# A change to a kernel

A Trainium2 kernel in raw Bass. Each change is traced through the code before it is run; then its result is given, and at the end why.

## The inputs

From the reference program:

~~~python
kernel_name = 'mk_gnn_resnorm_d4_gnn_r32_61b624'
~~~

The reference program's inputs, by name, type and shape:

~~~text
x: float32 [3125, 64]
src: int32 [100000]
dst: int32 [100000]
edge_attr_64: float32 [100000, 64]
edge_type_8: int32 [100000]
L0_gnn_W_self: float32 [64, 64]
L0_gnn_b_self: float32 [64]
L0_gnn_W: float32 [8, 64, 64]
L0_gnn_att_src: float32 [8, 64]
L0_gnn_att_dst: float32 [8, 64]
L0_gnn_bias: float32 [8, 64]
L1_gnn_weight1: float32 [64, 64]
L1_gnn_weight2: float32 [64, 64]
L2_gnn_W_msg: float32 [3, 64, 64]
L2_gnn_W_self: float32 [3, 64, 64]
L2_gnn_b: float32 [3, 64]
L3_gnn_u: float32 [16, 32]
L3_gnn_W1: float32 [128, 128]
L3_gnn_b1: float32 [128]
L3_gnn_W2: float32 [128, 128]
L3_gnn_b2: float32 [128]
L3_gnn_Wa: float32 [128, 224]
L3_gnn_ba: float32 [128]
L3_gnn_Wb: float32 [64, 128]
L3_gnn_bb: float32 [64]
~~~

## The kernel

This version passes the check below. Parts that the changes do not touch are left out, as marked.

~~~python
from contextlib import ExitStack
import concourse.bass as bass
from concourse import mybir
from concourse.alu_op_type import AluOpType as ALU
ACT = mybir.ActivationFunctionType
AX = mybir.AxisListType.X
F32 = mybir.dt.float32
BF16 = mybir.dt.bfloat16
F16 = mybir.dt.float16
I32 = mybir.dt.int32
U32 = mybir.dt.uint32
P = 128
N = 3125
E = 100000
D = 64
R = 8
H = 128
DU = 32
NT = -(-N // P)
NP = NT * P
PAD_NODE = -(-N // 16) * 16
EC = -(-E // P)
EP = EC * P
GN = P // R
NG = PAD_NODE // GN + 1
GW = 208
B = 8
NB0 = -(-((E + (NG - 1) * (P - 1)) // P + -(-(EP - E) // P)) // (2 * B)) * 2
NB3 = -(-(EC + NT + 1) // (2 * B)) * 2
NV = P * B
CR = (EP + P) // (20 * P) * P
MW = 7
RW = MW + D
TW = D + 2
SPARE = NP
NACC = 4
BIG = float(2.0 ** 100)
SLOPE = 0.2
EPS = 1e-5
CW = 512
# ... lines 41 to 52 stand in the diff
    def __init__(self, eng, sem):
        self.eng, self.sem, self.n = eng, sem, 0
# ... lines 55 to 70 left out
def constants(nc, k):
    with Stage(nc) as c:
# ... lines 73 to 75 left out
        def _(pool):
# ... lines 77 to 83 left out
            nc.gpsimd.iota(k.iota_wide[:], [[1, AW]], base=0, channel_multiplier=0,
# ... lines 85 to 88 left out
                           allow_small_or_imprecise_dtypes=True)
# ... lines 90 to 101 stand in the diff
            nc.gpsimd.affine_select(out=k.tri[:], in_=k.ones_f[:], compare_op=ALU.is_ge, fill=0.0, base=0,
# ... lines 103 to 114 left out
def edge_keys(nc, k):
    with Stage(nc) as c:
        def sb(name, shape, dt=F32):
            return c.enter_context(nc.sbuf_tensor(name, shape, dt))
        def sem(name):
            return c.semaphore(name)
# ... lines 121 to 125 left out
        src_f = sb("src_f", [P, EC])
# ... lines 127 to 130 left out
        low = sb("low", [P, 98 * 8])
        high_hot = sb("high_hot", [P, 98 * 8, 16], BF16)
        low_hot = sb("low_hot", [P, 98 * 8, 16], BF16)
        rec = sb("rec", [P, EC, MW])
        pair = sb("pair", [P, P])
        fold = sb("fold", [P, 16])
        count = sb("count", [16, 16])
        unsorted = sb("unsorted", [P, 1])
        pad_rec = sb("pad_rec", [P, MW])
        hist = c.enter_context(nc.psum_tensor("hist", [P, P], F32))
        folded = c.enter_context(nc.psum_tensor("folded", [P, 512], F32))
        loaded, key_step, hot_ready, hist_ready = sem("loaded"), sem("key_step"), sem("hot_ready"), sem("hist_ready")
        pair_ready, fold_ready, count_ready, rec_ready = (sem("pair_ready"), sem("fold_ready"), sem("count_ready"),
                                                          sem("rec_ready"))
        rec_written, count_written, unsorted_ready = sem("rec_written"), sem("count_written"), sem("unsorted_ready")
        fold_const = sem("fold_const")
        pad_step = sem("pad_step")
        block = c.enter_context(nc.Block())
        @block.sync
        def _(sp):
            sp.dma_start(dst_i[:], k.dst[0:EP].rearrange("(p j) -> p j", p=P)).then_inc(loaded, 16)
            sp.dma_start(src_i[:], k.src[0:EP].rearrange("(p j) -> p j", p=P)).then_inc(loaded, 16)
            sp.dma_start(type_i[:], k.type[0:EP].rearrange("(p j) -> p j", p=P)).then_inc(loaded, 16)
# ... lines 154 to 160 stand in the diff
            sp.wait_ge(rec_written, 32)
            sp.wait_ge(count_written, 16)
        @block.gpsimd
        def _(pool):
            step = Steps(pool, pad_step)
# ... lines 166 to 171 stand in the diff
                pool.wait_ge(fold_const, j)
                nc.gpsimd.tensor_add(fold[:], fold[:], k.ident[:, 16 * j:16 * j + 16]).then_inc(fold_const, 1)
        @block.vector
        def _(dve):
            step = Steps(dve, key_step)
# ... lines 177 to 181 left out
            v.memset(high[:, EC:], -1.0).then_inc(key_step, 1)
            step.n += 1
            step(v.tensor_copy(high[:, 0:EC], tmp_i[:]))
            v.memset(low[:, EC:], -1.0).then_inc(key_step, 1)
# ... lines 186 to 193 left out
            v.tensor_copy(src_f[:], src_i[:]).then_inc(key_step, 1)
            v.tensor_copy(dst_f[:], dst_i[:]).then_inc(key_step, 1)
            v.tensor_copy(next_f[:], next_i[:]).then_inc(key_step, 1)
            step.n += 3
            step(v.tensor_copy(type_f[:], type_i[:]))
            v.scalar_tensor_tensor(rec[:, :, 0].bitcast(U32), src_f[:], float(R), type_f[:], ALU.mult,
                                   ALU.add).then_inc(key_step, 1)
            v.scalar_tensor_tensor(rec[:, :, 1], dst_f[:], float(R), type_f[:], ALU.mult,
                                   ALU.add).then_inc(key_step, 1)
            v.tensor_copy(rec[:, :, 2], src_f[:]).then_inc(key_step, 1)
            v.tensor_copy(rec[:, :, 3], dst_f[:]).then_inc(key_step, 1)
            v.tensor_single_scalar(tmp_i[:], src_i[:], 7, ALU.arith_shift_right).then_inc(key_step, 1)
# ... lines 206 to 212 stand in the diff
                                   ALU.add).then_inc(rec_ready, 1)
# ... lines 214 to 222 left out
            v.tensor_reduce(count[:], folded[0:16, 0:P].rearrange("a (j b) -> a b j", b=16), AX,
                            ALU.add).then_inc(count_ready, 1)
# ... lines 225 to 244 left out
def schedule(nc, k):
    with Stage(nc) as c:
        def sb(name, shape, dt=F32):
            return c.enter_context(nc.sbuf_tensor(name, shape, dt))
        def sem(name):
            return c.semaphore(name)
# ... lines 251 to 337 left out
def node_tables(nc, k):
    with Stage(nc) as c:
        def sb(name, shape, dt=F32):
            return c.enter_context(nc.sbuf_tensor(name, shape, dt))
        def sem(name):
            return c.semaphore(name)
# ... lines 344 to 350 left out
        group_b = sb("group_b", [P, NV])
        prev_b = sb("prev_b", [P, NV])
        visit_hot = sb("visit_hot", [100, 2, NV])
        tile_f = sb("tile_f", [P, NV])
# ... lines 355 to 361 stand in the diff
        v_ps = c.enter_context(nc.psum_tensor("v_ps", [P, 4, CW], F32))
# ... lines 363 to 370 left out
        def _(sp):
# ... lines 372 to 375 left out
            sp.dma_start(group_b[:], k.visit_f[0, 1:1 + NV].partition_broadcast(P)).then_inc(v_loaded, 16)
# ... lines 377 to 427 left out
        def _(dve):
# ... lines 429 to 434 left out
            for t in range(NT):
# ... lines 436 to 439 left out
                v.tensor_copy(rows[:, t % 2, :, D + 1:TW],
                              s_ps[:, t % 2, 0:R].unsqueeze(2)).then_inc(s_copied, 1)
            dve.wait_ge(v_loaded, 16 * 7)
            step(v.tensor_copy(over_row[:], k.start_row[:, :, 2]))
            step(v.tensor_scalar(over_row[:], over_row[:], float(SLOTS - 1), None, ALU.is_lt))
# ... lines 445 to 448 left out
            for a in range(2):
# ... lines 450 to 456 stand in the diff
            dve.wait_ge(by_visit_copied, 1)
# ... lines 458 to 460 left out
            step(v.tensor_tensor(dst_rest[:], k.dst_v[:], k.dst_parts[:, 0], ALU.subtract))
            step(v.tensor_copy(k.dst_parts[:, 1], dst_rest[:]))
            step(v.tensor_tensor(k.dst_parts[:, 2], dst_rest[:], k.dst_parts[:, 1], ALU.subtract))
            dve.wait_ge(by_visit_copied, 2)
def group_records(nc, k):
    with Stage(nc) as c:
        def sb(name, shape, dt=F32):
            return c.enter_context(nc.sbuf_tensor(f"gr_{name}", shape, dt))
        def sem(name):
            return c.semaphore(f"gr_{name}")
# ... lines 471 to 479 left out
        rec = sb("rec", [P, RW])
        before = c.enter_context(nc.psum_tensor("gr_before", [P, CW], F32))
# ... lines 482 to 563 left out
        self.eng, self.sem, self.base, self.n = eng, sem, 0, 0
# ... lines 565 to 571 left out
    def step(self, ins):
        self(ins)
        self.wait()
class Turn:
# ... lines 576 to 585 left out
    def has(self, d):
        return self.it is not None or 0 <= self.o + d < NB0
    def after(self, d):
        return self.o >= d
# ... lines 590 to 598 left out
def attention(nc, k):
    with Stage(nc) as c:
        def sb(name, shape, dt=F32):
            return c.enter_context(nc.sbuf_tensor(f"at_{name}", shape, dt))
        def ps(name, shape, dt=F32):
            return c.enter_context(nc.psum_tensor(name, shape, dt))
        def sem(name):
# ... lines 606 to 619 stand in the diff
        run = sb("run", [P, 2, B + 1])
# ... lines 621 to 632 left out
        masked = ps("masked", [P, B, P])
# ... lines 634 to 640 stand in the diff
        parts_step = sem("parts_step")
        hot_ready, far_ready, masked_ready, top_ready = (sem("hot_ready"), sem("far_ready"), sem("masked_ready"),
                                                            sem("top_ready"))
        hit_ready, hit_t_ready, fade_asked, fade_ready = (sem("hit_ready"), sem("hit_t_ready"), sem("fade_asked"),
                                                          sem("fade_ready"))
        pick_ready, picked_ready, zed_taken, weight_asked = (sem("pick_ready"), sem("picked_ready"), sem("zed_taken"),
# ... lines 647 to 654 stand in the diff
        iota_high = sb("iota_high", [P, NT])
# ... lines 656 to 658 left out
        def _(sp):
            def load(n, d):
# ... lines 661 to 668 left out
                for u in range(B):
                    sp.dma_start(rec[:, s, u, :], k.meta[bass.ds(offs[u], P), :]).then_inc(rec_loaded[s], 16)
# ... lines 671 to 677 left out
            def step(n):
                if n.has(4):
                    load(n, 4)
                if n.it is not None and n.o == RING:
                    records(n.it, CR)
            for o in range(4):
                load(Turn(o), 0)
# ... lines 685 to 696 stand in the diff
        def _(pool):
            def step(n):
                if not n.has(0):
                    return
                s = n.o % RING
                pool.wait_ge(rec_loaded[s], (n.round(0) + 1) * (16 * B))
                if n.after(RING):
                    pool.wait_ge(hw_ready, n(1, 1 - RING))
                pool.sem_inc(passed, 1)
                for u in range(B):
                    pool.indirect_dma_start(hs[:, s, u, :], None, k.table,
                                            bass.IndirectOffsetOnAxis(rec[:, s, u, 0:1].bitcast(U32), 0)
                                            ).then_inc(gathered[s], 16)
# ... lines 710 to 713 left out
        def _(act):
            a = nc.scalar
            def turned(n, d, h):
                s, half = (n.o + d) % 2, slice(4 * h, 4 * h + 4)
                act.wait_ge(masked_ready, n(2, 2 * d + h + 1))
                if h == 0 and n.after(2 - d):
                    act.wait_ge(picked_ready, n(1, d - 1))
                a.activation(hit_t[:, s, half], masked[:, half], ACT.Identity, bias=k.ones_f[:, 0:1],
                             scale=1.0 / BIG).then_inc(hit_t_ready, 1)
            def hits(n, h):
                s, half = n.o % 2, slice(4 * h, 4 * h + 4)
                if h == 0:
                    act.wait_ge(far_ready, n(1, 1))
                    if n.after(2):
                        act.wait_ge(sums_ready, n(1, -1))
                a.activation(hit[:, s, half], far[:, s, half], ACT.Identity, bias=k.ones_f[:, 0:1],
                             scale=1.0 / BIG).then_inc(hit_ready, 1)
            def keep(n, d, i):
# ... lines 732 to 738 stand in the diff
                              ).then_inc(count_written[(n.o + d) % 2], 16)
            def step(n):
                if n.has(1):
                    keep(n, 1, 0)
                    keep(n, 1, 1)
                if n.has(-1):
                    act.wait_ge(weight_asked, n(1))
                    a.activation(weight[:, (n.o + 1) % 2], lz[:, (n.o + 1) % 2], ACT.Exp).then_inc(weight_ready, 1)
                if n.has(1):
                    keep(n, 1, 2)
                if n.has(0):
                    hits(n, 0)
                if n.has(1):
                    keep(n, 1, 3)
                if n.has(0):
                    act.wait_ge(fade_asked, n(1, 1))
                    a.activation(fade[:, n.o % 3], fade_in[:, n.o % 2], ACT.Exp).then_inc(fade_ready, 1)
                if n.has(1):
                    keep(n, 1, 4)
                if n.has(0):
                    hits(n, 1)
                if n.has(1):
                    keep(n, 1, 5)
                    turned(n, 1, 0)
                    keep(n, 1, 6)
                    turned(n, 1, 1)
                    keep(n, 1, 7)
                    store(n, 1)
            turns(act, -1, step)
        @block.tensor
        def _(pe):
            def scores(n, d, h):
                if h == 0:
                    pe.wait_ge(far_ready, n(1, d + 1))
                    if n.after(1 - d):
                        pe.wait_ge(top_ready, n(1, d))
# ... lines 775 to 798 stand in the diff
                    pe.wait_ge(hw_ready, n(1, d + 1))
                    pe.wait_ge(hit_ready, n(2, 2 * d + 2))
                    if n.after(1 - d):
# ... lines 802 to 807 left out
            def carries(n, d):
                s, past = (n.o + d) % 2, (n.o + d + 1) % 2
                _, at = nc.values_load_multi_w_load_instructions(
                    k.start_row[0:1, bass.ds(n(1, d), 1), 0:2].rearrange("a p c -> a (p c)"),
                    engines=[mybir.EngineType.PE], min_val=0, max_val=B,
# ... lines 813 to 828 stand in the diff
                    carries(n, 1)
                    pe.wait_ge(hot_ready, n(1, 2))
                    counts(n, 1, 0)
                if n.has(-2):
                    gather_sums(n, -2, 0)
                if n.has(1):
                    counts(n, 1, 1)
                if n.has(-2):
                    gather_sums(n, -2, 1)
                if n.has(1):
                    counts(n, 1, 2)
                    scores(n, 1, 0)
# ... lines 841 to 859 stand in the diff
                if n.after(1 - d) or u:
# ... lines 861 to 864 left out
            def step(n):
                here, back, next2, past = n.has(0), n.has(-1), n.has(2), n.has(-2)
                s, w = n.o % 2, (n.o + 1) % 2
                vis = bass.ds(n(B), B) if here else None
                if here:
                    dve.wait_ge(masked_ready, n(2, 2))
                    dve.wait_ge(hit_t_ready, n(2, 2))
                    v.tensor_reduce(top[:, s], masked[:], AX, ALU.max).then_inc(top_ready, 1)
                    v.tensor_copy(pick[:, s, 0:3], k.dst_parts[:, :, vis]).then_inc(best_step, 1)
# ... lines 874 to 891 stand in the diff
                    dve.wait_ge(zed_taken, n(1))
                    v.tensor_tensor(zed[:, w], hs[:, (n.o - 1) % RING, :, D + 1], drawn[:, w, :, 0], ALU.add).then_inc(zed_step, 1)
                if here:
# ... lines 895 to 903 left out
                if back:
                    dve.wait_ge(zed_step, n(3, -1))
                    v.tensor_tensor(zed[:, w], zed[:, w], drawn[:, w, :, 1], ALU.subtract).then_inc(zed_step, 1)
# ... lines 907 to 913 left out
                if here:
# ... lines 915 to 918 left out
                    v.tensor_tensor(best_rest[:, s], best[:, s], pick[:, s, 3], ALU.subtract).then_inc(parts_step, 1)
# ... lines 920 to 922 left out
                if next2:
                    m, q = n.o % 2, (n.o + 2) % RING
# ... lines 925 to 962 stand in the diff
                        min_val=0, max_val=NG, skip_runtime_bounds_check_because="clamped to the spare group")[1]
                    dve.wait_ge(sums_ready, n(1, -1))
                    dve.wait_ge(fade_ready, n(1, -1))
                for u in range(B):
# ... lines 967 to 972 left out
                    if back and u == 3:
                        dve.wait_ge(weight_ready, n(1))
                        v.tensor_tensor(hw[:, w], hs[:, (n.o - 1) % RING],
                                        weight[:, w].unsqueeze(2).to_broadcast([P, B, TW]), ALU.mult).then_inc(hw_ready, 1)
            v.memset(k.zero_f[:], 0.0).then_inc(run_start, 1)
# ... lines 978 to 986 stand in the diff
            dve.wait_ge(acc_step, NB0 * B)
            dve.wait_ge(deg_added, NB0)
def finish_attention(nc, k):
    with Stage(nc) as c:
        def sb(name, shape, dt=F32):
            return c.enter_context(nc.sbuf_tensor(name, shape, dt))
        def sem(name):
            return c.semaphore(name)
# ... lines 995 to 1063 left out
def layernorm(nc, k, name, x_t=None, out=None, ahead=()):
    with Stage(nc) as c:
        def sb(n, shape, dt=F32):
            return c.enter_context(nc.sbuf_tensor(f"{name}_{n}", shape, dt))
        def sem(n):
            return c.semaphore(f"{name}_{n}")
# ... lines 1070 to 1074 left out
        ln_step, var_ready, std_ready, normed, turned_ready, stored = (sem("step"), sem("var_ready"), sem("std_ready"),
                                                                       sem("normed"), sem("turned_ready"), sem("stored"))
# ... lines 1077 to 1134 left out
def load_chunk(nc, k, sp, q):
    for g in [-1, *range(0, groups_of_chunk(q), 8)]:
        a, b = q * CG + g + 8, 1 if g < 0 else 8
        _, at = nc.values_load_multi_w_load_instructions(
# ... lines 1139 to 1145 stand in the diff
    order = list(order)
    degree = layer == 0
    fresh, taken = (AHEAD, 0) if degree else (HELD, HELD)
    with Stage(nc) as c:
        def sb(n, shape, dt=F32):
            return c.enter_context(nc.sbuf_tensor(f"{name}_{n}", shape, dt))
        def sem(n):
            return c.semaphore(f"{name}_{n}")
        S = 5
        M = D + 1 if degree else D
        rest = sb("rest", [P, NT, D])
        parts = sb("parts", [P, NT, 4, D], BF16)
        extra = sb("extra", [P, AW], F16)
# ... lines 1159 to 1167 left out
        step_sem, deg_asked, root_ready = sem("step"), sem("deg_asked"), sem("root_ready")
        own_ready = sem("own_ready")
        extra_loaded, extra_ready, extra_added, skipped = (sem("extra_loaded"), sem("extra_ready"), sem("extra_added"),
# ... lines 1171 to 1183 left out
        def _(sp):
            for i, q in enumerate(order):
                if i >= fresh:
                    if i >= HELD:
                        sp.wait_ge(used, i - HELD + 1)
                    load_chunk(nc, k, sp, q)
            def more(i, first):
                at = nc.values_load_multi_w_load_instructions(
                    k.start_row[0:1, bass.ds(i, 1), 2], engines=[mybir.EngineType.SP],
# ... lines 1193 to 1199 stand in the diff
                    more(i, False)
# ... lines 1201 to 1203 left out
        def _(pe):
            def chunk_sums(i, q):
# ... lines 1206 to 1216 left out
                for t in range(NT):
                    if i == 0 and t % S == 0:
                        pe.wait_ge(v_ready, t // S + 1)
                    near = k.chunk[:, q % HELD, 1:1 + wide[1], t * GN:(t + 1) * GN]
# ... lines 1221 to 1241 left out
            def more(i, first):
# ... lines 1243 to 1246 left out
                for t in range(NT):
                    near = extra[:, t * GN:(t + 1) * GN]
# ... lines 1249 to 1287 left out
        def _(dve):
# ... lines 1289 to 1310 left out
            def own(q):
                dve.wait_ge(k.chunk_loaded[q % HELD], due[q])
                for g in range(groups_of_chunk(q), 0, -1):
                    at = k.chunk[:, q % HELD, g, :]
# ... lines 1315 to 1330 left out
            def more(i, first):
# ... lines 1332 to 1337 left out
                at = k.agg_t[0:M, bass.ds(col, GN)]
# ... lines 1339 to 1353 left out
        def sb(n, shape, dt=F32):
            return c.enter_context(nc.sbuf_tensor(f"deg_{n}", shape, dt))
        def sem(n):
            return c.semaphore(f"deg_{n}")
# ... lines 1358 to 1423 left out
def linear_layer(nc, k, i):
    last = i == 2
    with Stage(nc) as c:
        def sb(n, shape, dt=F32):
            return c.enter_context(nc.sbuf_tensor(f"lin{i}_{n}", shape, dt))
        def sem(n):
            return c.semaphore(f"lin{i}_{n}")
# ... lines 1431 to 1478 left out
def edge_tables(nc, k):
    with Stage(nc) as c:
        def sb(n, shape, dt=F32):
            return c.enter_context(nc.sbuf_tensor(f"et_{n}", shape, dt))
        def sem(n):
            return c.semaphore(f"et_{n}")
# ... lines 1485 to 1489 left out
        b2_sum = sb("b2_sum", [3, H])
# ... lines 1491 to 1507 left out
        def _(dve):
# ... lines 1509 to 1511 left out
            for q in range(7):
# ... lines 1513 to 1519 left out
                step(v.tensor_tensor(k.y[:, t0:t1, 2], rest[:, q % 2, 0:w], k.y[:, t0:t1, 1], ALU.subtract))
            dve.wait_ge(loaded, 80)
            step(v.tensor_copy(b2_part[:, 0], b2[:]))
            step(v.tensor_tensor(b2_rest[:], b2[:], b2_part[:, 0], ALU.subtract))
            step(v.tensor_copy(b2_part[:, 1], b2_rest[:]))
            step(v.tensor_tensor(b2_part[:, 2], b2_rest[:], b2_part[:, 1], ALU.subtract))
# ... lines 1526 to 1532 stand in the diff
        def sb(n, shape, dt=F32):
            return c.enter_context(nc.sbuf_tensor(f"el_{n}", shape, dt))
        def ps(n, shape, dt=F32):
            return c.enter_context(nc.psum_tensor(f"el_{n}", shape, dt))
        def sem(n):
            return c.semaphore(f"el_{n}")
        rec = sb("rec", [P, 2, B, D])
        pair = sb("pair", [P, 2, B, 2])
        ends = sb("ends", [P, 2, B, 2])
        near = sb("near", [P, 2, B])
        miss = sb("miss", [P, 2, B, P], BF16)
        hit_t = sb("hit_t", [P, 2, B, P], BF16)
        low = sb("low", [P, 2, B])
# ... lines 1546 to 1551 left out
        ea_t = sb("ea_t", [D, 2, CW])
# ... lines 1553 to 1558 left out
        h1_ps = ps("h1_ps", [P, CW])
        h2_ps = ps("h2_ps", [P, CW])
# ... lines 1561 to 1563 left out
        step_sem, ends_ready, miss_ready, miss_t_ready, hit_t_ready = (sem("step"), sem("ends_ready"), sem("miss_ready"),
# ... lines 1565 to 1607 left out
        def _(pe):
# ... lines 1609 to 1631 left out
            def tiles_of(m):
                return nc.values_load_multi_w_load_instructions(
                    k.visit_row[0:1, 1, bass.ds(m * B, B)], engines=[mybir.EngineType.PE],
                    min_val=0, max_val=NT, skip_runtime_bounds_check_because="clamped to the spare tile")[1]
            def product1(q, j, n1, tiles, first):
                s, h = (j // 2) % 2, j % 2
                pe.wait_ge(ea_copied, q + 1)
# ... lines 1639 to 1660 stand in the diff
                pe.wait_ge(h2_done, q + 1)
# ... lines 1662 to 1810 left out
def node_update(nc, k):
    with Stage(nc) as c:
        def sb(n, shape, dt=F32):
            return c.enter_context(nc.sbuf_tensor(f"nu_{n}", shape, dt))
        def sem(n):
            return c.semaphore(f"nu_{n}")
# ... lines 1817 to 1823 left out
        ps = c.enter_context(nc.psum_tensor("nu_ps", [P, 7, CW], F32))
# ... lines 1825 to 1891 left out
def gnn_stack_kernel(nc, x_rows, x_cols, src, dst, edge_type, edge_attr, w_cat, w_t, att_src, att_dst,
# ... lines 1893 to 1899 left out
    k.w1a, k.w1b_in, k.w2_in, k.b1_in, k.b2_rows = w1a, w1b, w2, b1, b2_rows
    k.wa_x, k.wa_m, k.wa_u, k.u0, k.wb, k.ba, k.bb = wa_x, wa_m, wa_u, u0, wb, ba, bb
# ... lines 1902 to 1908 stand in the diff
    k.count_row = dram("count_row", [GW])
    k.visit_i = dram("visit_i", [4, NV], I32)
    k.start_i = dram("start_i", [P, 4], I32)
    k.visit_f = dram("visit_f", [2, NV + 1])
    k.table = dram("table", [NP * R, TW])
    k.score_row = dram("score_row", [2, NP * R])
    with ExitStack() as c:
        def sb(name, shape, dt=F32):
            return c.enter_context(nc.sbuf_tensor(name, shape, dt))
        c.enter_context(nc.allow_non_contiguous_dma(reason="tables of a few thousand words, laid out once"))
# ... lines 1919 to 1925 stand in the diff
        k.spare_col = sb("spare_col", [P, 1])
# ... lines 1927 to 1933 stand in the diff
        k.relations = sb("relations", [P, GN])
# ... lines 1935 to 1939 left out
        k.out_deg = sb("out_deg", [P, NT])
# ... lines 1941 to 1950 left out
        with ExitStack() as c0:
            def sb0(name, shape, dt=F32):
                return c0.enter_context(nc.sbuf_tensor(name, shape, dt))
            k.zero = sb0("zero", [P, ZW])
            with ExitStack() as ck:
                k.group_f = ck.enter_context(nc.sbuf_tensor("group_f", [P, EC], F32))
# ... lines 1957 to 1961 left out
            with ExitStack() as c1:
                def sb1(name, shape, dt=F32):
                    return c1.enter_context(nc.sbuf_tensor(name, shape, dt))
                k.self_v = sb1("self_v", [P, NV])
# ... lines 1966 to 1972 stand in the diff
                attention(nc, k)
                finish_attention(nc, k)
        with ExitStack() as c2:
            def sb2(name, shape, dt=F32):
                return c2.enter_context(nc.sbuf_tensor(name, shape, dt))
            k.agg_t = sb2("agg_t", [P, NP])
# ... lines 1979 to 1981 left out
            k.chunk_loaded = [c2.enter_context(nc.semaphore(f"chunk_loaded{s}")) for s in range(HELD)]
# ... lines 1983 to 1994 left out
        with ExitStack() as c3:
            def sb3(name, shape, dt=F32):
                return c3.enter_context(nc.sbuf_tensor(name, shape, dt))
            k.y = sb3("y", [P, NT + 1, 3, H], BF16)
# ... lines 1999 to 2005 stand in the diff
# ... lines 2006 to 2040 left out
~~~

## The check

Each version is built for the chip and then run in the instruction-level simulator with its race detector on. The run must end, and the outputs must be finite and agree with the reference within bounds. A version can fail by a data race, a semaphore race, a deadlock, NaN or inf, wrong values, a read of memory that it has not written, or a refusal by the build. The simulator fills memory that was never written with NaN and refuses most reads of bytes that still belong to an earlier tile. The race detector takes semaphore waits and drains, with what follows from them, as order. Queue order serves between TensorE's matmuls and transposes, except in the row-tile case below; on another engine it does not order a compute instruction's write after an earlier compute instruction's read, whatever the distance. It also counts as data races, when nothing orders them, two engines on one PSUM bank and 32-partition quadrant, reads included; two matmuls from different row tiles of one tiling mode into one bank and quadrant; and two Pool instructions in which different Q7 cores both read or both write the same 16 partitions, the cores being counted from each operand's start partition. A wait on an engine's compute instruction covers its earlier compute instructions. Most reads of SBUF or PSUM bytes last written under another tensor's name are refused, padding included.

## Change 1, to the kernel above

~~~diff
--- before.py
+++ after.py
@@ -41,12 +41,13 @@
 DC = -(-NP // CW)
 RING = 6
 AW = NT * GN
+SW = AW + NT
 SLOTS = NB0 * B + 1
 PG = NP // GN
 CG = CW // GN
 HELD = 4
 AHEAD = 1
-ZW = (NP + P) // 4
+ZW = (NP + P) // 8
 assert NB0 * B <= NV and NB3 * B <= NV and NG < GW
 assert NB0 % RING == 2 and 2 * P * B <= 2048 and NB0 <= P
 class Steps:
@@ -90,12 +91,11 @@
             nc.gpsimd.memset(k.ones_f[:], 1.0)
             nc.gpsimd.memset(k.ident[:], 0.0)
             nc.gpsimd.memset(k.ident_b[:], 0.0)
-            nc.gpsimd.memset(k.big_ident[:], 0.0)
             nc.gpsimd.memset(k.carry_by[:], 0.0)
             nc.gpsimd.memset(k.eps[:], EPS)
             nc.gpsimd.memset(k.zero_b[:], 0.0)
             step(nc.gpsimd.memset(k.zero[:], 0.0))
-            for t, v in ((k.ident[:], 1.0), (k.ident_b[:], 1.0), (k.big_ident[:], -BIG), (k.carry_by[:, 0], 1.0),
+            for t, v in ((k.ident[:], 1.0), (k.ident_b[:], 1.0), (k.carry_by[:, 0], 1.0),
                          (k.carry_by[:, 1], -1.0)):
                 nc.gpsimd.affine_select(out=t, in_=t, compare_op=ALU.not_equal, fill=v, base=0,
                                         pattern=[[-1, P]], channel_multiplier=1)
@@ -154,7 +154,7 @@
             sp.dma_start(next_i[:], k.dst[1:1 + EP].rearrange("(p j) -> p j", p=P)).then_inc(loaded, 16)
             sp.wait_ge(rec_ready, 1)
             sp.dma_start(k.meta[0:EP, :].rearrange("(p j) c -> p j c", p=P), rec[:]).then_inc(rec_written, 16)
-            sp.wait_ge(pad_step, 2)
+            sp.wait_ge(pad_step, 3)
             sp.dma_start(k.meta[EP:EP + P, :], pad_rec[:]).then_inc(rec_written, 16)
             sp.wait_ge(count_ready, 1)
             sp.dma_start(k.count_row.rearrange("(a b) -> a b", b=16), count[0:GW // 16, :]).then_inc(count_written, 16)
@@ -166,6 +166,8 @@
             nc.gpsimd.memset(pad_rec[:], 0.0).then_inc(pad_step, 1)
             step.n = 1
             pool.wait_ge(pad_step, 1)
+            nc.gpsimd.memset(pad_rec[:, 4:5], 1e6).then_inc(pad_step, 1)
+            step.n += 1
             step(nc.gpsimd.memset(pad_rec[:, 1:2], 1e6))
             nc.gpsimd.tensor_copy(fold[:], k.ident[:, 0:16]).then_inc(fold_const, 1)
             for j in range(1, 8):
@@ -206,7 +208,8 @@
             step.n += 5
             step(v.scalar_tensor_tensor(k.group_f[:], high[:, 0:EC], float(GN), low[:, 0:EC], ALU.mult, ALU.add))
             step(v.tensor_copy(rec[:, :, 6], tmp_i[:]))
-            v.scalar_tensor_tensor(rec[:, :, 4], rec[:, :, 6], -float(P), src_f[:], ALU.mult, ALU.add).then_inc(key_step, 1)
+            step(v.scalar_tensor_tensor(rec[:, :, 4], rec[:, :, 6], -float(P), src_f[:], ALU.mult, ALU.add))
+            v.scalar_tensor_tensor(rec[:, :, 4], k.group_f[:], 2.0 * P, rec[:, :, 4], ALU.mult, ALU.add).then_inc(key_step, 1)
             step.n += 1
             step(v.scalar_tensor_tensor(rec[:, :, 5], rec[:, :, 6], float(GN), dst_f[:], ALU.mult, ALU.add))
             v.scalar_tensor_tensor(rec[:, :, 5], k.group_f[:], -float(GN), rec[:, :, 5], ALU.mult,
@@ -355,7 +358,7 @@
         hundred = sb("hundred", [P, 2])
         over_row = sb("over_row", [1, P])
         over_any = sb("over_any", [1, 1])
-        none = sb("none", [P, AW], F16)
+        none = sb("none", [P, SW], F16)
         dst_rest = sb("dst_rest", [P, NV])
         h_ps = c.enter_context(nc.psum_tensor("h_ps", [P, 2, CW], F32))
         s_ps = c.enter_context(nc.psum_tensor("s_ps", [P, 2, CW], F32))
@@ -450,7 +453,7 @@
                 step(v.tensor_scalar(visit_hot[:, a, :], group_b[0:100, :], hundred[0:100, a:a + 1], None, ALU.is_equal))
             step(v.tensor_tensor(k.fresh[:], group_b[:], prev_b[:], ALU.not_equal))
             step(v.tensor_scalar(k.fresh[:], k.fresh[:], -BIG, None, ALU.mult))
-            step(v.tensor_scalar(k.key_base[:], group_b[:], float(P), (P - 1) / 2.0, ALU.mult, ALU.add))
+            step(v.tensor_copy(k.group_v[:], group_b[:]))
             step(v.tensor_scalar(k.tile_base[:], tile_f[:], float(P), None, ALU.mult))
             dve.wait_ge(by_visit_ready, 1)
             v.tensor_copy(k.dst_v[:], v_ps[:, 2:4, :].rearrange("p i c -> p (i c)")).then_inc(by_visit_copied, 1)
@@ -606,14 +609,13 @@
             return c.semaphore(f"at_{name}")
         rec = sb("rec_s", [P, RING, B, MW])
         hs = sb("hs", [P, RING, B, TW])
-        key = sb("key", [P, 2, B])
+        key = sb("key", [P, 2, B], F16)
         low = sb("low_at", [P, 2, B])
-        miss = sb("miss", [P, 2, B, P], BF16)
+        miss = sb("miss", [P, 2, P, B], F16)
         far = sb("far", [P, 2, B, P])
         low_hot = sb("src_low_hot", [P, 2, B, P], F16)
-        pair_hot = sb("pair_hot", [P, 2, B, AW], F16)
-        high_hot = sb("src_high_hot", [P, 2, B, NT], F16)
-        count = sb("count_s", [P, 2, B + 1, AW], F16)
+        pair_hot = sb("pair_hot", [P, 2, B, SW], F16)
+        count = sb("count_s", [P, 2, B + 1, SW], F16)
         hit = sb("hit", [P, 2, B, P])
         hit_t = sb("hit_t", [P, 2, B, P], BF16)
         top = sb("top", [P, 2, B])
@@ -634,7 +636,6 @@
         picked = ps("picked", [P, CW])
         sums = ps("sums_ps", [P, 2, CW])
         near = ps("near_ps", [P, 2, CW])
-        deg = picked[:, 6 * B:6 * B + NT]
         rec_loaded = [sem(f"rec_loaded{s}") for s in range(RING)]
         gathered = [sem(f"gathered{s}") for s in range(RING)]
         best_step, fade_step, zed_step, key_step = sem("best_step"), sem("fade_step"), sem("zed_step"), sem("key_step")
@@ -647,8 +648,8 @@
                                                              sem("weight_asked"))
         weight_ready, hw_ready, sums_ready, acc_step = (sem("weight_ready"), sem("hw_ready"), sem("sums_ready"),
                                                         sem("acc_step"))
-        near_ready, count_ready, deg_ready, count_written = (sem("near_ready"), sem("count_ready"), sem("deg_ready"),
-                                                             [sem("count_written0"), sem("count_written1")])
+        near_ready, count_ready, count_written = (sem("near_ready"), sem("count_ready"),
+                                                  [sem("count_written0"), sem("count_written1")])
         deg_added = sem("deg_added")
         iota_ready, run_start, passed = sem("iota_ready"), sem("run_start"), sem("passed")
         acc_loaded, sums_zeroed, rec_written = sem("acc_loaded"), sem("sums_zeroed"), sem("records_written")
@@ -685,12 +686,12 @@
             sp.dma_start(k.acc[:], k.table[0:(NG + 1) * P, :].rearrange("(g k) f -> k g f", k=P)).then_inc(acc_loaded, 16)
             turns(sp, 0, step)
             for a in range(NACC):
-                for i in range(4):
+                for i in range(8):
                     sp.dma_start(k.sums_flat[a].rearrange("(p r) h -> p (r h)", p=P)[:, i * ZW:(i + 1) * ZW],
                                  k.zero[:]).then_inc(sums_zeroed, 16)
             records(PARTS, EP + P - PARTS * CR)
             sp.wait_ge(rec_written, 16 * (PARTS + 1))
-            sp.wait_ge(sums_zeroed, 64 * NACC)
+            sp.wait_ge(sums_zeroed, 128 * NACC)
             for s in range(2):
                 sp.wait_ge(count_written[s], 16 * (NB0 // 2))
         @block.gpsimd
@@ -732,7 +733,7 @@
                 if i == 0 and n.after(2 - d):
                     act.wait_ge(count_written[(n.o + d) % 2], n.pairs(d) * 16)
                 act.wait_ge(near_ready, n(B, d * B + i + 1))
-                a.copy(count[:, (n.o + d) % 2, i, :], near[:, (n.o + d) % 2, 0:AW]).then_inc(count_ready, 1)
+                a.copy(count[:, (n.o + d) % 2, i, 0:AW], near[:, (n.o + d) % 2, 0:AW]).then_inc(count_ready, 1)
             def store(n, d):
                 act.wait_ge(count_ready, n(B, d * B + B))
                 act.dma_start(k.slots[:, bass.ds(n(B, d * B), B), :], count[:, (n.o + d) % 2, 0:B]
@@ -775,24 +776,17 @@
                 for u in range(4 * h, 4 * h + 4):
                     t = pe.transpose(masked[:, u, :], far[:, (n.o + d) % 2, u, :], k.ident[:])
                 t.then_inc(masked_ready, 1)
-            def picks(n):
+            def picks(n, h):
                 s = n.o % 2
-                pe.wait_ge(pick_ready, n(1, 1))
-                pe.wait_ge(hit_t_ready, n(2, 2))
-                if n.after(1):
-                    pe.wait_ge(zed_taken, n(1))
-                for u in range(B):
+                if h == 0:
+                    pe.wait_ge(pick_ready, n(1, 1))
+                    pe.wait_ge(hit_t_ready, n(2, 2))
+                    if n.after(1):
+                        pe.wait_ge(zed_taken, n(1))
+                for u in range(4 * h, 4 * h + 4):
                     m = pe.matmul(picked[:, 6 * u:6 * u + 6], hit_t[:, s, u, :], pick[:, s, :, u], start=True, stop=True)
-                m.then_inc(picked_ready, 1)
-            def degrees(n, d):
-                s = (n.o + d) % 2
-                if n.after(1 - d):
-                    pe.wait_ge(deg_added, n(1, d))
-                if n.after(1):
-                    pe.wait_ge(zed_taken, n(1))
-                for u in range(B):
-                    m = pe.matmul(deg, low_hot[:, s, u, :], high_hot[:, s, u, :], start=(u == 0), stop=(u == B - 1))
-                m.then_inc(deg_ready, 1)
+                if h == 1:
+                    m.then_inc(picked_ready, 1)
             def gather_sums(n, d, h):
                 s = (n.o + d) % 2
                 if h == 0:
@@ -813,16 +807,18 @@
                     skip_runtime_bounds_check_because="a visit of a batch, or the zeros behind it")
                 if n.after(1 - d):
                     pe.wait_ge(count_ready, n(B, d * B))
+                    if n.after(2 - d):
+                        pe.wait_ge(deg_added, n(1, d - 1))
                 else:
-                    pe.wait_ge(run_start, 4)
+                    pe.wait_ge(run_start, 5)
                 for i in range(2):
-                    pe.matmul(near[:, s, 0:AW], k.carry_by[:, i, :],
+                    pe.matmul(near[:, s, 0:SW], k.carry_by[:, i, :],
                               count[:, past, bass.ds(at[i], 1), :].rearrange("p i c -> p (i c)"), start=(i == 0), stop=False)
             def counts(n, d, i):
                 s = (n.o + d) % 2
                 if i:
                     pe.wait_ge(count_ready, n(B, d * B + i))
-                pe.matmul(near[:, s, 0:AW], low_hot[:, s, i, :], pair_hot[:, s, i, :], start=False,
+                pe.matmul(near[:, s, 0:SW], low_hot[:, s, i, :], pair_hot[:, s, i, :], start=False,
                           stop=True, skip_group_check=(i > 0)).then_inc(near_ready, 1)
             def step(n):
                 if n.has(1):
@@ -841,19 +837,21 @@
                     counts(n, 1, 3)
                     scores(n, 1, 1)
                     counts(n, 1, 4)
+                if n.has(0):
+                    picks(n, 0)
+                if n.has(1):
                     counts(n, 1, 5)
+                if n.has(0):
+                    picks(n, 1)
+                if n.has(1):
                     counts(n, 1, 6)
-                    degrees(n, 1)
-                if n.has(0):
-                    picks(n)
-                if n.has(1):
                     counts(n, 1, 7)
             turns(pe, -1, step)
         @block.vector
         def _(dve):
             v = nc.vector
             def pairs(n, d, u):
-                return v.tensor_scalar(pair_hot[:, (n.o + d) % 2, u, :], k.iota_wide[:],
+                return v.tensor_scalar(pair_hot[:, (n.o + d) % 2, u, 0:AW], k.iota_wide[:],
                                        rec[:, (n.o + d) % RING, u, 5:6], None, ALU.is_equal)
             def update(groups, n, d, u):
                 a = k.acc[:, bass.ds(groups[u], 1), :].rearrange("p g f -> p (g f)")
@@ -874,18 +872,16 @@
                 if n.has(1):
                     q = (n.o + 1) % RING
                     dve.wait_ge(gathered[q], (n.round(1) + 1) * (16 * B))
-                    dve.wait_ge(key_step, n(5, 10))
+                    dve.wait_ge(key_step, n(3, 6))
                     if n.after(1):
                         dve.wait_ge(hit_ready, n(2))
-                    v.scalar_tensor_tensor(far[:, w], miss[:, w], -BIG, hs[:, q, :, D + 1:D + 2].to_broadcast([P, B, P]),
+                    v.scalar_tensor_tensor(far[:, w], miss[:, w].rearrange("p j u -> p u j"), -BIG, hs[:, q, :, D + 1:D + 2].to_broadcast([P, B, P]),
                                            ALU.mult, ALU.add).then_inc(far_ready, 1)
                 if back:
                     dve.wait_ge(picked_ready, n(1))
                     v.tensor_reduce(drawn[:, w], picked[:, 0:6 * B].rearrange("p (u w i) -> p u w i", w=2, i=3), AX,
                                     ALU.add).then_inc(zed_taken, 1)
                 if here:
-                    dve.wait_ge(deg_ready, n(1, 1))
-                    v.tensor_tensor(k.out_deg[:], k.out_deg[:], deg, ALU.add).then_inc(deg_added, 1)
                     dve.wait_ge(top_ready, n(1, 1))
                     v.tensor_tensor(top[:, s], top[:, s], k.dst_v[:, vis], ALU.add).then_inc(best_step, 1)
                 if back:
@@ -925,38 +921,35 @@
                     dve.wait_ge(rec_loaded[q], (n.round(2) + 1) * (16 * B))
                     if n.after(0):
                         dve.wait_ge(near_ready, n(B, B))
-                        dve.wait_ge(deg_ready, n(1, 1))
-                    v.tensor_tensor(key[:, m], rec[:, q, :, 1], k.key_base[:, bass.ds(n(B, 2 * B), B)],
-                                    ALU.subtract).then_inc(key_step, 1)
+                    v.scalar_tensor_tensor(key[:, m], k.group_v[:, bass.ds(n(B, 2 * B), B)], -float(P), rec[:, q, :, 1],
+                                           ALU.mult, ALU.add).then_inc(key_step, 1)
+                    v.scalar_tensor_tensor(low[:, m], k.group_v[:, bass.ds(n(B, 2 * B), B)], -2.0 * P, rec[:, q, :, 4],
+                                           ALU.mult, ALU.add).then_inc(key_step, 1)
                 if here:
                     dve.wait_ge(fade_step, n(4, 2))
                     v.tensor_tensor(old[:, s], old[:, s], k.self_v[:, vis], ALU.max).then_inc(fade_step, 1)
                     dve.wait_ge(parts_step, n(4, 4))
                     v.tensor_tensor(pick[:, s, 5], best_rest[:, s], pick[:, s, 4], ALU.subtract).then_inc(pick_ready, 1)
-                if next2:
-                    dve.wait_ge(key_step, n(5, 11))
-                    v.tensor_scalar(low[:, m], key[:, m], -(P - 1) / 2.0, (P - 1) / 2.0, ALU.max, ALU.min).then_inc(key_step, 1)
                 if here:
                     dve.wait_ge(fade_step, n(4, 3))
                     v.scalar_tensor_tensor(lrelu_old[:, s], old[:, s], SLOPE, old[:, s], ALU.mult,
                                            ALU.max).then_inc(fade_step, 1)
                 if next2:
-                    dve.wait_ge(key_step, n(5, 12))
-                    v.tensor_tensor(low[:, m], low[:, m], key[:, m], ALU.subtract).then_inc(key_step, 1)
+                    dve.wait_ge(key_step, n(3, 7))
+                    v.tensor_tensor(miss[:, m], key[:, m].unsqueeze(1).to_broadcast([P, P, B]), k.iota_rep[:],
+                                    ALU.not_equal).then_inc(key_step, 1)
                 if here:
                     dve.wait_ge(fade_step, n(4, 4))
                     v.tensor_tensor(fade_in[:, s], lrelu_old[:, s], best[:, s], ALU.subtract).then_inc(fade_asked, 1)
                 if next2:
-                    dve.wait_ge(key_step, n(5, 13))
-                    v.scalar_tensor_tensor(low[:, m], low[:, m], 2.0 * P, rec[:, q, :, 4], ALU.mult,
-                                           ALU.add).then_inc(key_step, 1)
-                    v.tensor_tensor(high_hot[:, m], rec[:, q, :, 6].unsqueeze(2).to_broadcast([P, B, NT]),
+                    v.tensor_tensor(pair_hot[:, m, :, AW:SW], rec[:, q, :, 6].unsqueeze(2).to_broadcast([P, B, NT]),
                                     iota_high[:].unsqueeze(1).to_broadcast([P, B, NT]), ALU.is_equal)
-                    v.tensor_tensor(miss[:, m], key[:, m].unsqueeze(2).to_broadcast([P, B, P]),
-                                    k.iota_mid[:].unsqueeze(1).to_broadcast([P, B, P]), ALU.not_equal).then_inc(key_step, 1)
-                    dve.wait_ge(key_step, n(5, 14))
+                    dve.wait_ge(key_step, n(3, 8))
                     v.tensor_tensor(low_hot[:, m], low[:, m].unsqueeze(2).to_broadcast([P, B, P]),
                                     k.iota_low[:].unsqueeze(1).to_broadcast([P, B, P]), ALU.is_equal)
+                if here:
+                    dve.wait_ge(count_ready, n(B, B))
+                    v.tensor_tensor(k.out_deg[:], k.out_deg[:], near[:, s, AW:SW], ALU.add).then_inc(deg_added, 1)
                 if past:
                     groups = nc.values_load_multi_w_load_instructions(
                         k.att_row[0:1, 1, bass.ds(n(B, -2 * B), B)], engines=[mybir.EngineType.DVE],
@@ -978,9 +971,10 @@
             v.memset(run[:, 1, B:B + 1], -BIG).then_inc(run_start, 1)
             v.memset(run[:, 0, 0:1], -BIG).then_inc(run_start, 1)
             v.memset(count[:, :, B, :], 0.0).then_inc(run_start, 1)
-            v.tensor_scalar(k.iota_mid[:], k.iota_row[:], -(P - 1) / 2.0, None, ALU.add).then_inc(run_start, 1)
+            v.memset(count[:, :, 0:B, AW:SW], 0.0).then_inc(run_start, 1)
+            v.tensor_copy(k.iota_rep[:], k.iota_row[:].unsqueeze(2).to_broadcast([P, P, B])).then_inc(run_start, 1)
             v.memset(k.out_deg[:], 0.0).then_inc(run_start, 1)
-            dve.wait_ge(run_start, 6)
+            dve.wait_ge(run_start, 7)
             dve.wait_ge(iota_ready, 1)
             dve.wait_ge(acc_loaded, 16)
             turns(dve, -2, step)
@@ -1139,7 +1133,7 @@
             k.final_row[0:1, a:a + b], engines=[mybir.EngineType.SP],
             min_val=0, max_val=SLOTS - 1, skip_runtime_bounds_check_because="a visit, or the slot of zeros")
         for j in range(b):
-            sp.dma_start(k.chunk[:, q % HELD, g + j + 1:g + j + 2, :], k.slots[:, bass.ds(at[j], 1), :]
+            sp.dma_start(k.chunk[:, q % HELD, g + j + 1:g + j + 2, :], k.slots[:, bass.ds(at[j], 1), 0:AW]
                          ).then_inc(k.chunk_loaded[q % HELD], 16)
 def neighbour_sum(nc, k, layer, order):
     name = f"sum{layer}"
@@ -1193,7 +1187,7 @@
                     min_val=0, max_val=SLOTS - 1, skip_runtime_bounds_check_because="a visit, or the slot of zeros")[1][0]
                 if not first:
                     sp.wait_ge(extra_ready, i)
-                sp.dma_start(extra[:].unsqueeze(1), k.slots[:, bass.ds(at, 1), :]).then_inc(extra_loaded, 16)
+                sp.dma_start(extra[:].unsqueeze(1), k.slots[:, bass.ds(at, 1), 0:AW]).then_inc(extra_loaded, 16)
             with sp.If(heavy(mybir.EngineType.SP) > 0):
                 more(0, True)
                 with sp.Fori(1, NB0) as i:
@@ -1526,7 +1520,8 @@
             step(v.tensor_scalar(b2_sum[:], b2_part[:, 0], k.ident[0:3, 0:1], None, ALU.mult))
             for i in (1, 2):
                 step(v.scalar_tensor_tensor(b2_sum[:], b2_part[:, i], k.ident[0:3, i:i + 1], b2_sum[:], ALU.mult, ALU.add))
-            step(v.tensor_copy(k.b2_parts[:], b2_sum[:]))
+            for u in range(4):
+                step(v.tensor_copy(k.b2_parts[:, u], b2_sum[:]))
             step(v.memset(k.ones_b[:], 1.0))
 def edge_loop(nc, k):
     with Stage(nc) as c:
@@ -1639,22 +1634,21 @@
                 pe.wait_ge(hit_t_ready, n1)
                 if not first:
                     pe.wait_ge(h1_done, q)
+                pe.matmul(h1_ps[:], k.w1b[:], ea_t[:, j % 2, :], start=True, stop=False)
                 for u in range(4):
-                    pe.matmul(h1_ps[:, u * P:(u + 1) * P], k.w1b[:], ea_t[:, j % 2, u * P:(u + 1) * P], start=True,
-                              stop=False)
                     for i in range(3):
                         m = pe.matmul(h1_ps[:, u * P:(u + 1) * P],
                                       k.y[:, bass.ds(tiles[4 * h + u], 1), i, :].rearrange("p t h -> p (t h)"),
-                                      hit_t[:, s, 4 * h + u, :], start=False, stop=(i == 2))
+                                      hit_t[:, s, 4 * h + u, :], start=False, stop=(u == 3 and i == 2))
                 m.then_inc(h1_ready, 1)
             def product2(q, j, first):
                 pe.wait_ge(h1_done, q + 1)
                 if not first:
                     pe.wait_ge(h2_done, q)
+                pe.matmul(h2_ps[:], k.ones_b[:], k.b2_parts[:].rearrange("i u h -> i (u h)"), start=True, stop=False)
                 for u in range(4):
-                    pe.matmul(h2_ps[:, u * P:(u + 1) * P], k.ones_b[:], k.b2_parts[:], start=True, stop=False)
                     m = pe.matmul(h2_ps[:, u * P:(u + 1) * P], h1[:, j % 2, u * P:(u + 1) * P], k.w2[:], start=False,
-                                  stop=True)
+                                  stop=(u == 3))
                 m.then_inc(h2_ready, 1)
             def join_rows(q, j, n1, first):
                 s, h = (j // 2) % 2, j % 2
@@ -1902,7 +1896,7 @@
     def dram(name, shape, dt=F32):
         return nc.dram_tensor(name, shape, dt, kind="Internal").ap()
     k.sums_flat = [dram(f"sums{a}", [NP + P, H]) for a in range(NACC)]
-    k.slots = dram("slots", [P, SLOTS, AW], F16)
+    k.slots = dram("slots", [P, SLOTS, SW], F16)
     k.meta = dram("meta", [EP + P, MW])
     k.meta_copy = dram("meta_copy", [EP, MW])
     k.attr = dram("attr", [2 * (EP + P), D])
@@ -1919,7 +1913,7 @@
         k.iota_row = sb("iota_row", [P, P])
         k.iota_p = sb("iota_p", [P, 1])
         k.visit_col = sb("visit_col", [P, B])
-        k.iota_mid = sb("iota_mid", [P, P], BF16)
+        k.iota_rep = sb("iota_rep", [P, P, B], F16)
         k.iota_low = sb("iota_low", [P, P], F16)
         k.iota_wide = sb("iota_wide", [P, AW], F16)
         k.carry_by = sb("carry_by", [P, 2, P], F16)
@@ -1927,7 +1921,6 @@
         k.ones_f = sb("ones_f", [P, P])
         k.ident = sb("ident", [P, P])
         k.ident_b = sb("ident_b", [P, P], BF16)
-        k.big_ident = sb("big_ident", [P, P], BF16)
         k.zero_b = sb("zero_b", [P, CW], BF16)
         k.tri = sb("tri", [P, P])
         k.below = sb("below", [P, P])
@@ -1966,7 +1959,7 @@
                 k.dst_v = sb1("dst_v", [P, NV])
                 k.dst_parts = sb1("dst_parts", [P, 3, NV], BF16)
                 k.fresh = sb1("fresh", [P, NV])
-                k.key_base = sb1("key_base", [P, NV])
+                k.group_v = sb1("group_v", [P, NV])
                 k.att_row = sb1("att_row", [1, 2, NV], I32)
                 k.acc = sb1("acc", [P, NG + 1, TW])
                 node_tables(nc, k)
@@ -1999,7 +1992,7 @@
             k.w1b = sb3("w1b", [D, H])
             k.w2 = sb3("w2", [H, H])
             k.b1 = sb3("b1", [H, 1])
-            k.b2_parts = sb3("b2_parts", [3, H], BF16)
+            k.b2_parts = sb3("b2_parts", [3, 4, H], BF16)
             k.ones_b = sb3("ones_b", [3, P], BF16)
             edge_tables(nc, k)
             edge_loop(nc, k)
~~~

### Trace

1. The hunks, in order.
- Constants: `SW = AW + NT` = 400 + 25 = 425; `ZW` 832 to 416.
- `constants`: `big_ident` removed.
- `edge_keys`: Pool memset of `pad_rec[:, 4:5]`, SP waits `pad_step` 3; `rec[:, :, 4]` gains 256·group.
- `node_tables`: `none` is SW wide; `group_v` replaces `key_base`.
- `attention` buffers: `key` F16, `miss` [P,2,P,B] F16, `pair_hot` and `count` SW wide; `high_hot`, `deg`, `deg_ready` removed.
- SP: 8 zeroing DMAs per table, `sums_zeroed` 128·NACC.
- ACT `keep`: copies columns 0:AW only.
- PE: `picks` halved, `degrees` removed, `carries` and `counts` write `near[:, s, 0:SW]`, new wait on `deg_added`, `run_start` 5.
- DVE: `key_step` 3 per batch, new `key`, `low`, `miss`; `out_deg` adds `near[:, s, AW:SW]`; a new memset, `run_start` 7.
- `load_chunk`, `more`: read `0:AW` of `slots`.
- `edge_tables`, `edge_loop`: `b2_parts` four times; one 512-column opening matmul.

2. Sizes. (NP+P)·H/P = 3328 words per partition = 8 × 416; 8 DMAs × 16 = 128 per table, matching the wait. SW fp32 is 1700 B, inside one 2 KiB bank; `near[:, 0]` and `near[:, 1]` are separate banks. SBUF per partition: `key_base` and `group_v` equal; `zero` −1664 B, `big_ident` −256, `iota_rep` 2048 against 256, `count` +900, `pair_hot` +800 against `high_hot` −800. Net under 1 KiB in `attention`; the total cannot be formed.

3. `pad_step`. First memset gives 1, `pool.wait_ge(pad_step, 1)`, column 4 memset gives 2, column 1 memset gives 3. The columns are disjoint and SP waits for 3. In `edge_keys` the second write to `rec[:, :, 4]` follows a `step(...)`, whose body is left out; `step.n += 1` still counts one bare increment.

4. `run_start`. DVE increments: `zero_f` 1, two `run` memsets 2 and 3, `count[:, :, B, :]` 4, `count[:, :, 0:B, AW:SW]` 5, `iota_rep` 6, `out_deg` 7. PE's first `carries` waits 5, so both `count` memsets are covered. ACT's `store` reads the new columns after `count_ready`, which follows `near_ready` and so PE's wait. Those columns stay zero, so the carry matmuls put zero into `near[:, s, AW:SW]` and the eight `counts` give one batch's degrees.

5. `key_step`. In step o, batch o+2 increments to 3o+7 (`key`), 3o+8 (`low`), 3o+9 (`miss`). Step −2: 1, 2, 3. `miss` waits `n(3, 7)` = 1, `low_hot` waits `n(3, 8)` = 2. `far` in step −1 waits `n(3, 6)` = 3, batch 0's `miss`. Step 50: `far` waits 156, batch 51's `miss` (3·49+9). The counts agree.

6. Values. `key` = dst·8 + type − 128·group is 0..127 for a matching record, exact in F16; a foreign record lies outside 0..127 after rounding. A pad record has 1e6, beyond the F16 range; does it become inf? If so it feeds only `not_equal`, whose result is 1, yet inf "on the way" is possible. How the simulator treats that conversion is not stated. `low` stays fp32: 256·(group difference) + src low, outside 0..127 for a foreign record.

7. Removed waits. `degrees` held `deg_added` at `n(1, d)` and `zed_taken`. `picks(n, 0)` keeps `zed_taken` at `n(1)`. DVE loses `deg_ready`; its write of `pair_hot[:, m, :, AW:SW]` is covered by `dve.wait_ge(near_ready, n(B, B))`, all `counts` of batch o. `picked_ready` rides the last matmul of half 1, and the Trainium skill, "PSUM — Partial Sum Buffer", states that matmuls complete in program order.

8. The new DVE read against its own batch. In step o, `dve.wait_ge(count_ready, n(B, B))` = 8o+8: all eight ACT copies of batch o are done, each after `near_ready`. For o = 0 the value is 8, and bank 0 is finished by PE and ACT. The slice starts at byte 1600, aligned, and it is the only PSUM input.

9. The same read against batch o+1. That batch uses the other bank, and its earlier DVE read (batch o−1) precedes `carries` through `deg_added`; no overlap there.

10. The same read against batch o+2, same bank. Does `carries` for batch b = o+d wait for DVE's read of batch b−2? DVE increments `deg_added` once per `here` step, so batch j's read brings it to j+1; the closing `dve.wait_ge(deg_added, NB0)` agrees. Batch b−2 needs b−1. The wait is `n(1, d - 1)` = o+d−1 = b−1. For b = 2: 1, the read of batch 0. For b = 99 (NB0 = 100): 98, the read of batch 97. The guard `n.after(2 - d)` starts at b = 2. ACT's copies of batch b come after PE's matmuls, so they follow the read too. The bank is guarded on both sides.

11. Deadlock? DVE step o waits `count_ready` 8o+8, produced in ACT step o−1. That step needs `fade_asked` o and `weight_asked` o−1 from DVE steps before o, and PE step o−1. PE step o−1 needs `hot_ready` o+1 (DVE step o−2), `deg_added` o−1 (DVE step o−2), `pick_ready` o (DVE step o−1), and `hit_t_ready` 2o from ACT step o−2. `picks(n, 0)` now precedes `counts` 5; its `zed_taken` wait at PE step o is o, given by DVE step o after `picked_ready` o and `masked_ready` 2o+2, both from PE step o−1. `pick_ready` o+1 in DVE step o comes before the new wait. ACT's `keep(n, 1, 5)` stalls on PE, with `fade` and `hits` already issued. No cycle shows in the printed lines.

12. Same-engine neighbours on DVE. `miss[:, m]` of batch o+2 overwrites what `far` of batch o read in step o−1; `top` in step o waits `masked_ready` 2o+2, which follows `far_ready` o+1. `key[:, m]` and `low[:, m]` were read in step o−2, covered by `key_step` 3o+6 and `near_ready` 8o+8. `out_deg` is read and written in each step: the add of step o−1 raised `deg_added` to o; DVE's later instructions of step o−1 are covered by waits such as `best_step` in step o, and `top_ready` o+1 covers every earlier DVE instruction.

13. `edge_loop`. One `start=True` matmul writes all 512 columns of `h1_ps`, setting their bits; later `start=False` matmuls accumulate on 128-column slices. `ea_t[:, j % 2, :]` is [64, 512]; `b2_parts` rearranged is [3, 512], all four slices written. The K=3 matmul now is followed by full-row matmuls of another tiling mode, so the row-tile rule does not apply. Does the group check accept sub-slices? `counts` carries `skip_group_check` for accumulating after `stop=True`; here `stop` falls only on the last matmul, so the group stays open. The check's text is not printed.

14. Weighing. No printed line gives a certain fault. Possible ones, ranked: a group-check refusal in `edge_loop`, inf in the F16 `key` for pad records, space. The riskiest new access is DVE's read of `near[:, s, AW:SW]`, closed by `dve.wait_ge(count_ready, n(B, B))` before and `pe.wait_ge(deg_added, n(1, d - 1))` after. The version is expected to pass.

Verdict before the run: it passes the check (chance of passing: 62 in 100).

### Result

The version produced NaN or inf.

~~~text
NonfiniteError: at_key has 69632 nonfinite elements, 53.125%
~~~

## Trying a fix

Step 6 raised this fault and left it open. The 131072 elements are `key[:, m]` broadcast to [P, P, B]; 69632 / P = 544 key values are nonfinite, likely four spare visits plus 32 pad rows. The pad's column 1 must leave a `key` that fits F16 yet lies outside 0..127.

~~~diff
--- before.py
+++ after.py
@@ -169,5 +169,5 @@
             nc.gpsimd.memset(pad_rec[:, 4:5], 1e6).then_inc(pad_step, 1)
             step.n += 1
-            step(nc.gpsimd.memset(pad_rec[:, 1:2], 1e6))
+            step(nc.gpsimd.memset(pad_rec[:, 1:2], float(2 * NG * P)))
             nc.gpsimd.tensor_copy(fold[:], k.ident[:, 0:16]).then_inc(fold_const, 1)
             for j in range(1, 8):
~~~

NG is 197, so the pad becomes 50432. Subtracting P times a group of at most NG leaves 25216 to 50432: finite in F16 and outside 0..127. Real keys stay near 25095 at most. Column 4 keeps 1e6, since `low` is fp32. No count or buffer changes. Left-out readers of column 1 and the accumulation groups in `edge_loop`, which this stop hid, remain the risks. Chance of passing: 74 in 100.

The patched version passed the check.

The run confirms that the finite pad ends the failure, and the other hunks run with it passed together, none proven alone. The patched version was not run on a chip. The patch cures the overflow itself: `miss` is still 1 for a pad, so nothing of the change is given up and no order is added. No left-out reader of column 1 failed on the new value in this run. That the spare visits are four, with 32 pad rows, and that a group in `group_v` is at most `NG`, rest on left-out lines. No other printed line needed mending for this check to pass.

## Why change 1 failed

The check lists NaN or inf among its failures, and the message shows that a non-finite operand stops the run, even one that feeds only `not_equal`. Before the change `key` was fp32, which holds the pad's 1e6. The only printed reader of `key` is that comparison, and an overflowed key also differs from every value of `iota_rep`. Likely only the checker objects (not run on a chip).

The trace in hindsight. Step 6 found the place and left it open at "How the simulator treats that conversion is not stated". The subtraction was never carried out: 1e6 − 128·group stays above 974,000 for every group up to `NG`, beyond the largest F16 value, 65,504, so overflow was certain once a pad record was loaded. Whether an inf is tolerated was answerable too, since the check names it as a failure. Step 14 then said "No printed line gives a certain fault" and ranked this below a group-check refusal. The patched version keeps those `edge_loop` matmuls and passes, so that refusal does not occur.

Step 10 is wrong in "NB0 = 100". (100000 + 196·127)//128 + 1 = 976, giving `NB0` = 122, which agrees with the assert `NB0 % RING == 2`. The last batch is 121 and waits for `deg_added` 120; the conclusion stands.

To carry over. When a change narrows a buffer from fp32 to F16, carry every sentinel, pad constant and extreme real value that reaches it through the arithmetic and compare the size of the result with 65,504. An overflow counts as a failure of this check even where the value only feeds a comparison.
